# A change to a kernel

A Trainium2 kernel in raw Bass for eight cores. Each change is traced through the code before it is run; then its result is given, and at the end why.

## The inputs

From the reference program:

~~~python
kernel_name = 'mk_recurrent_d1_jaxref_4096_7d2f2f'
def setup_inputs(seed: int = 0):
    np.random.seed(seed)
    _w = jnp.asarray
    def _L0_attn_setup():
        import jax, jax.numpy as jnp
        import numpy as np
        B, T, H, S, F, G = (2, 2048, 4096, 1024, 9984, 6)
        GRAD_ORDER_MIN = 4
        THD = 2.5
        key = jax.random.key(seed)
        ks = jax.random.split(key, 9)
        sc = 0.02
        hidden_states = jax.random.normal(ks[0], (B, T, H), jnp.float32)
        up_w = jax.random.normal(ks[1], (S, H), jnp.float32) * sc
        gate_w = jax.random.normal(ks[2], (S, H), jnp.float32) / np.sqrt(H)
        local_point = jax.random.normal(ks[3], (S,), jnp.float32)
        local_approx_output = jax.random.normal(ks[4], (H, S), jnp.float32) * sc
        fuse_weight = jax.random.normal(ks[5], (H, S, G), jnp.float32) * sc
        discount_factor = jnp.asarray(np.cumsum(np.log(np.arange(1, G + 1, dtype=np.float64))), jnp.float32)
        ffn_gate_w = jax.random.normal(ks[6], (F, H), jnp.float32) * sc
        ffn_up_w = jax.random.normal(ks[7], (F, H), jnp.float32) * sc
        ffn_down_w = jax.random.normal(ks[8], (H, F), jnp.float32) * sc
        return {'hidden_states': hidden_states, 'up_w': up_w, 'gate_w': gate_w, 'local_point': local_point, 'local_approx_output': local_approx_output, 'fuse_weight': fuse_weight, 'discount_factor': discount_factor, 'ffn_gate_w': ffn_gate_w, 'ffn_up_w': ffn_up_w, 'ffn_down_w': ffn_down_w}
    _L0_attn_in = _L0_attn_setup()
    def _L0_ffn_setup():
        import jax, jax.numpy as jnp
        import numpy as np
        MAX_THRESHOLD = 1.0 / 8.0
        SCALING = 32.0 / 16.0
        key = jax.random.key(seed)
        ks = jax.random.split(key, 8)
        B_, S, D, O, E, R = (4, 2048, 4096, 4096, 8, 16)
        sd = 1.0 / np.sqrt(D)
        return {'x': jax.random.normal(ks[0], (B_, S, D), jnp.float32), 'W_base': jax.random.normal(ks[1], (O, D), jnp.float32) * sd, 'b_base': jax.random.normal(ks[2], (O,), jnp.float32) * 0.01, 'W_gate': jax.random.normal(ks[3], (E, D), jnp.float32) * sd, 'W_thr': jax.random.normal(ks[4], (1, D), jnp.float32) * sd, 'b_thr': jax.random.normal(ks[5], (1,), jnp.float32) * 0.01, 'A': jax.random.normal(ks[6], (E, R, D), jnp.float32) * sd, 'B': jax.random.normal(ks[7], (O,), jnp.float32)[None, :, None] * jnp.zeros((E, O, R), jnp.float32) + jax.random.normal(jax.random.fold_in(key, 7), (E, O, R), jnp.float32) * (1.0 / np.sqrt(R))}
    _L0_ffn_in = _L0_ffn_setup()
    _d = {
        "L0_attn_hidden_states": _L0_attn_in["hidden_states"],
        "L0_attn_up_w": _L0_attn_in["up_w"],
        "L0_attn_gate_w": _L0_attn_in["gate_w"],
        "L0_attn_local_point": _L0_attn_in["local_point"],
        "L0_attn_local_approx_output": _L0_attn_in["local_approx_output"],
        "L0_attn_fuse_weight": _L0_attn_in["fuse_weight"],
        "L0_attn_discount_factor": _L0_attn_in["discount_factor"],
        "L0_attn_ffn_gate_w": _L0_attn_in["ffn_gate_w"],
        "L0_attn_ffn_up_w": _L0_attn_in["ffn_up_w"],
        "L0_attn_ffn_down_w": _L0_attn_in["ffn_down_w"],
        "L0_ffn_W_base": _L0_ffn_in["W_base"],
        "L0_ffn_b_base": _L0_ffn_in["b_base"],
        "L0_ffn_W_gate": _L0_ffn_in["W_gate"],
        "L0_ffn_W_thr": _L0_ffn_in["W_thr"],
        "L0_ffn_b_thr": _L0_ffn_in["b_thr"],
        "L0_ffn_A": _L0_ffn_in["A"],
        "L0_ffn_B": _L0_ffn_in["B"],
    }
    _x0 = _d["L0_attn_hidden_states"]
    _d["L0_attn_hidden_states"] = jax.random.normal(jax.random.fold_in(jax.random.key(seed), 1), (4, 4096, 4096), dtype=_x0.dtype)
    del _x0
    return _d
~~~

## The kernel

This version passes the check below. Parts that the changes do not touch are left out, as marked.

~~~python
from contextlib import ExitStack
import numpy as np
import concourse.bass as bass
import concourse.mybir as mybir
from concourse.bass_utils import run_bass_kernel_spmd
F32 = mybir.dt.float32
BF16 = mybir.dt.bfloat16
AF = mybir.ActivationFunctionType
ALU = mybir.AluOpType
AX = mybir.AxisListType
NCORE = 8
H = 4096
EPS = 1e-5
UP = 103
U_MOE = 8
U_D = 9
U_G = 87
NU = 2 * UP
NE = 128
KP = 67
PH = ((0, 17), (17, 17), (34, 17), (51, 16))
PROD_BLK = (0, 1, 2, 3, 4, 5, 6)
DBLK = 8192
EBLK = 8704
BXW = 60928
RAWW = 8704
SW = 2176
X11, W22, Y21, Z12 = 0, 1, 2, 3
SEMS = ("CST", "MST", "MSI", "BTB", "RW0", "RW1", "SQ", "ST", "LA", "LV", "NX", "BS",
        "PR", "SU", "DL", "TP", "AB", "CB", "TS", "KT0", "KT1",
        "HL", "MT", "GT", "MV", "MA", "WT", "WH",
        "K4", "K1", "V3", "F0", "F2", "E1", "C1", "C2", "YR", "ZR", "XR", "WR",
        "GC", "GM", "DC", "DM", "SC", "SM", "OC", "OM", "LC", "LM", "FC", "FM", "PF")
def is8(U):
    return U < NU and U % UP < U_D
def pr(U, p):
    if U < NU:
        tp, u = divmod(U, UP)
        return tp * 730 + (8 * u if u <= U_D else 72 + 7 * (u - U_D)) + p + 1
    return 1460 + 7 * (U - NU) + p + 1
def su(U, i):
    return 5 * (so(U) - 1) + i + 1
def so(U):
    if U < NU:
        tp, u = divmod(U, UP)
        return tp * 94 + u - U_D + 1
    return 188 + U - NU + 1
def rw(U):
    return 16 * (U // 2 + 1)
def npair(U):
    return 16 if U < NU else PH[(U - NU) // 16 % 4][1]
def e_of(U):
    e = U - NU
    return e // 64, e // 16 % 4, e % 16
def final(U):
    return U >= NU and e_of(U)[1] == 3
def fo(U):
    tp, _, h = e_of(U)
    return tp * 16 + h + 1
def tpn(tp, sc, i):
    return 7 * (tp * 4 + sc) + i + 1
def cb(tp, sc, op, i):
    return 2 * (tp * 28 + sc * 7 + op) + i + 1
def kt_b(tp, sc, op):
    return tp * 67 + sc * 7 + op
def kt_d(tp, i):
    return tp * 67 + 28 + i
def stored(kt):
    return 16 * (kt // 2 + 1)
def nx(tp, j):
    return 2 * (tp * 16 + j + 1)
def s_done(tp, kp, h):
    return 16 * (tp * 16 + h + 1) if kp == 0 else 16 * (tp * 32 + (kp - 1) * 16 + h + 1)
def build():
    nc = bass.Bass("TRN2", target_bir_lowering=False)
    EI = dict(kind="ExternalInput")
    x_q = nc.dram_tensor("x_q", [2, 4, 128, 8192], F32, **EI)
    wx = nc.dram_tensor("wx", [UP, 128, 8192], F32, **EI)
    we = nc.dram_tensor("we", [16, 128, KP * 512], F32, **EI)
    btb = nc.dram_tensor("btb", [128, H], F32, **EI)
    cstd = nc.dram_tensor("cstd", [128, 16], F32, **EI)
    mstd = nc.dram_tensor("mstd", [128, 164], F32, **EI)
    indd = nc.dram_tensor("indd", [8, 128], F32, **EI)
    out_d = nc.dram_tensor("out", [2, 16, 128, 2048], F32, kind="ExternalOutput")
    kd = nc.dram_tensor("kd", [2, 4, 7, 128, EBLK], BF16, kind="Internal")
    g_d = nc.dram_tensor("g_d", [2, 16, 128, 2048], F32, kind="Internal")
    s_d = nc.dram_tensor("s_d", [2, 16, 128, 2048], F32, kind="Internal")
    bx = nc.alloc_sbuf_tensor("bx", [128, BXW], BF16)
    raw = nc.alloc_sbuf_tensor("raw", [128, 2 * RAWW], BF16)
    sums = nc.alloc_sbuf_tensor("sums", [128, 5 * SW], BF16)
    misc = nc.alloc_sbuf_tensor("misc", [128, 8464], F32)
    miscb = misc.bitcast(BF16)
    P0 = nc.alloc_psum_tensor("P0", [128, 2048], F32)
    P1 = nc.alloc_psum_tensor("P1", [128, 2048], F32)
    def f(a, n):
        return misc[:, a:a + n]
    def quads(buf0, q, n=1):
        return misc[:, buf0 + q * 512:buf0 + (q + n) * 512]
    CST = 8448
    neglp, eps_c, c_bc = 0, 8, 9
    TILE0 = 2 * 6656
    CROSS0 = 2 * 6144
    DEL, PP, QQ = 0, 2048, 4096
    VA, VB = f(0, 512), f(512, 512)
    SG = 2048
    LG, HH = 1024, 4096
    WTB = miscb[0:8, 2048:3072]
    SMALL = 1536
    WHB = 2 * 5120
    MST = 5632
    GTB = 2048
    STG, SLD, GLD = 1024, 3072, 5120
    ones = sums[:, 2048:2176]
    ident = f(MST, 128)
    ind = miscb[0:8, 2 * (MST + 164):2 * (MST + 164) + 128]
    sq = [miscb[:, k * 1024:(k + 1) * 1024] for k in range(4)]
    l_mean, l_var, l_r = f(2048, 1024), f(3072, 1024), f(5120, 1024)
    m_bf = miscb[:, 8192:9216]
    def cst(c):
        return misc[:, CST + c:CST + c + 1]
    def bias_g(c):
        return misc[:, MST + 128 + c:MST + 129 + c]
    def tile(par, b, n=1):
        if par:
            return bx[:, 57344 + b * 512:57344 + (b + n) * 512]
        return miscb[:, TILE0 + b * 512:TILE0 + (b + n) * 512]
    def tile3(par):
        if par:
            return bass.AP(bx, 57344, [[BXW, 128], [512, 7], [1, 512]])
        return bass.AP(miscb, TILE0, [[16928, 128], [512, 7], [1, 512]])
    def cross(par, q):
        if par:
            return raw[:, q * RAWW + 8192:q * RAWW + 8704]
        return miscb[:, CROSS0 + q * 512:CROSS0 + (q + 1) * 512]
    def cross2(par):
        if par:
            return bass.AP(raw, 8192, [[2 * RAWW, 128], [RAWW, 2], [1, 512]])
        return bass.AP(miscb, CROSS0, [[16928, 128], [512, 2], [1, 512]])
    def two(ap):
        return ap.rearrange("p (a b) -> p a b", a=2)
    def wq(U, q, j):
        o = (U % 2) * RAWW + j * 512 + q * 128
        return raw[:, o:o + 128]
    def wqs(U, q):
        n = npair(U)
        return bass.AP(raw, (U % 2) * RAWW + q * 128, [[2 * RAWW, 128], [512, n], [1, 128]])
    def sm(i, j):
        return sums[:, i * SW + j * 128:i * SW + (j + 1) * 128]
    def sms(i, n):
        return bass.AP(sums, i * SW, [[5 * SW, 128], [128, n], [1, 128]])
    def blk(U, b, j):
        o = b * (DBLK if U < NU else EBLK) + j * 512
        return bx[:, o:o + 512]
    def bxs(b, nb, j, nj):
        return bass.AP(bx, b * DBLK + j * 512, [[BXW, 128], [DBLK, nb], [1, nj * 512]])
    with ExitStack() as ctx:
        sem = {name: ctx.enter_context(nc.semaphore(name)) for name in SEMS}
        XL = [ctx.enter_context(nc.semaphore(f"XL{d}")) for d in range(16)]
        BL = [ctx.enter_context(nc.semaphore(f"BL{b}")) for b in range(7)]
        RW = (sem["RW0"], sem["RW1"])
        KT = (sem["KT0"], sem["KT1"])
        block = ctx.enter_context(nc.Block())
        @block.sync
        def _(sync):
            def store_tile(kt, tp, k):
                sync.wait_ge(sem["TS"], kt + 1)
                sync.dma_start(
                    out=kd[tp, k // 17, :, :, (k % 17) * 512:(k % 17) * 512 + 512].rearrange("b p c -> p b c"),
                    in_=tile3(kt % 2)).then_inc(KT[kt % 2], 16)
            def load_phase(ph, b):
                U = NU + 16 * ph
                sync.wait_ge(sem["PR"], pr(U - 1, b if ph else min(b + 1, 6)))
                if ph == 0 and b == 0:
                    sync.wait_ge(KT[0], stored(132))
                    sync.wait_ge(KT[1], stored(133))
                n = PH[ph % 4][1] * 512
                sync.dma_start(out=bx[:, b * EBLK:b * EBLK + n],
                               in_=kd[ph // 4, ph % 4, b, :, 0:n]).then_inc(BL[b], 16)
            def load_sg(U, part):
                tp, _, h = e_of(U)
                c = 1024 if part == "C" else 0
                sync.wait_ge(sem["S" + part], s_done(tp, 2, h))
                if fo(U) > 1:
                    sync.wait_ge(sem["F" + part], fo(U) - 1)
                sync.dma_start(out=f(SLD + c, 1024), in_=s_d[tp, h, :, c:c + 1024]).then_inc(sem["L" + part], 16)
                sync.dma_start(out=f(GLD + c, 1024), in_=g_d[tp, h, :, c:c + 1024]).then_inc(sem["L" + part], 16)
            sync.dma_start(out=f(CST, 16), in_=cstd[:, :]).then_inc(sem["CST"], 16)
            for tp in range(2):
                for sc in range(4):
                    for op in range(7):
                        store_tile(kt_b(tp, sc, op), tp, op * 4 + sc)
                sync.wait_ge(sem["TP"], tpn(tp, 3, 6))
                sync.wait_ge(sem["CB"], cb(tp, 3, 6, 1))
                sync.dma_start(out=f(MST, 164), in_=mstd[:, :]).then_inc(sem["MST"], 16)
                for i in range(39):
                    if tp == 0 and 2 <= i < 34:
                        tq, j = divmod(i - 2, 16)
                        sync.dma_start(
                            out=out_d[tq, j, :, :].rearrange("p (q c) -> p q c", q=4),
                            in_=x_q[tq, :, :, j * 512:(j + 1) * 512].rearrange("q p c -> p q c")
                        ).then_inc(sem["PF"], 16)
                    store_tile(kt_d(tp, i), tp, 28 + i)
                for j in range(16):
                    U = tp * UP + U_G + j
                    sync.wait_ge(sem["YR"], so(U))
                    sync.wait_ge(sem["ZR"], so(U))
                    sync.dma_start(out=g_d[tp, j, :, 1024:2048], in_=f(GTB + 1024, 1024)).then_inc(sem["GC"], 16)
                    sync.wait_ge(sem["XR"], so(U))
                    sync.wait_ge(sem["WR"], so(U))
                    sync.dma_start(out=g_d[tp, j, :, 0:1024], in_=f(GTB, 1024)).then_inc(sem["GM"], 16)
            for b in range(7):
                load_phase(0, b)
            sync.wait_ge(sem["GC"], 512)
            sync.wait_ge(sem["GM"], 512)
            for e in range(NE):
                U = NU + e
                tp, kp, h = e_of(U)
                last = h == 15 and e + 1 < NE
                nxt = e + 1 < NE and final(U + 1)
                if nxt:
                    load_sg(U + 1, "C")
                if last:
                    for b in range(5):
                        load_phase(e // 16 + 1, b)
                if kp == 0:
                    sync.wait_ge(sem["YR"], so(U))
                    sync.wait_ge(sem["ZR"], so(U))
                    sync.dma_start(out=s_d[tp, h, :, 1024:2048], in_=f(STG + 1024, 1024)).then_inc(sem["DC"], 16)
                if last:
                    for b in range(5, 7):
                        load_phase(e // 16 + 1, b)
                if nxt:
                    load_sg(U + 1, "M")
                if kp == 0:
                    sync.wait_ge(sem["C1"], so(U))
                    sync.wait_ge(sem["C2"], so(U))
                    sync.dma_start(out=s_d[tp, h, :, 0:1024], in_=f(STG, 1024)).then_inc(sem["DM"], 16)
        @block.gpsimd
        def _(gpsimd):
            def load_w(U):
                if U >= NU + NE:
                    return
                if U >= 2:
                    if is8(U - 2):
                        gpsimd.wait_ge(sem["PR"], pr(U - 2, 7))
                    else:
                        gpsimd.wait_ge(sem["PR"], pr(U - 2, 1))
                        gpsimd.wait_ge(sem["SU"], su(U - 2, 4))
                if U < NU:
                    src, n = wx[U % UP, :, :], 8192
                else:
                    tp, kp, h = e_of(U)
                    src, n = we[h, :, PH[kp][0] * 512:(PH[kp][0] + PH[kp][1]) * 512], PH[kp][1] * 512
                o = (U % 2) * RAWW
                gpsimd.dma_start(out=raw[:, o:o + n], in_=src).then_inc(RW[U % 2], 16)
            def load_x(tp, d):
                q, g = 2 * (d // 8) + d % 2, d % 8 // 2
                if tp:
                    gpsimd.wait_ge(sem["PR"], pr(UP - 1, 6 if q >= 2 else 4))
                o = (3 + q) * DBLK + g * 2048
                gpsimd.dma_start(out=bx[:, o:o + 2048],
                                 in_=x_q[tp, q, :, g * 2048:(g + 1) * 2048]).then_inc(XL[d], 16)
            for tp in range(2):
# ... lines 264 to 268 left out
                for u in range(UP):
                    U = tp * UP + u
                    load_w(U + 2)
                    if u == U_D:
                        gpsimd.wait_ge(sem["MST"], 16 * (tp + 1))
                        gpsimd.dma_start(out=ind, in_=indd[:, :]).then_inc(sem["MSI"], 16)
                    if u == U_D + 40:
                        gpsimd.wait_ge(sem["WH"], 2 * (tp + 1))
                        gpsimd.dma_start(out=miscb[:, 2048:4096], in_=btb[:, 0:2048]).then_inc(sem["BTB"], 16)
                        gpsimd.dma_start(out=miscb[:, 8192:10240], in_=btb[:, 2048:4096]).then_inc(sem["BTB"], 16)
                if tp == 0:
                    for d in range(16):
                        load_x(1, d)
            gpsimd.wait_ge(sem["PF"], 512)
            for e in range(NE):
                U = NU + e
                tp, kp, h = e_of(U)
                load_w(U + 2)
                if kp == 1 or kp == 2:
                    gpsimd.wait_ge(sem["YR"], so(U))
                    gpsimd.wait_ge(sem["ZR"], so(U))
                    name = "DC" if kp == 1 else "SC"
                    gpsimd.wait_ge(sem[name], s_done(tp, kp - 1, h))
                    gpsimd.dma_start(out=s_d[tp, h, :, 1024:2048], in_=f(STG + 1024, 1024),
                                     accum_op=ALU.add).then_inc(sem["SC"], 16)
                    gpsimd.wait_ge(sem["C1"], so(U))
                    gpsimd.wait_ge(sem["C2"], so(U))
                    name = "DM" if kp == 1 else "SM"
                    gpsimd.wait_ge(sem[name], s_done(tp, kp - 1, h))
                    gpsimd.dma_start(out=s_d[tp, h, :, 0:1024], in_=f(STG, 1024),
                                     accum_op=ALU.add).then_inc(sem["SM"], 16)
                if kp == 3:
                    gpsimd.wait_ge(sem["FC"], fo(U))
                    gpsimd.dma_start(out=out_d[tp, h, :, 1024:2048], in_=f(STG + 1024, 1024),
                                     accum_op=ALU.add).then_inc(sem["OC"], 16)
                    gpsimd.wait_ge(sem["FM"], fo(U))
                    gpsimd.dma_start(out=out_d[tp, h, :, 0:1024], in_=f(STG, 1024),
                                     accum_op=ALU.add).then_inc(sem["OM"], 16)
            gpsimd.wait_ge(sem["OC"], 512)
            gpsimd.wait_ge(sem["OM"], 512)
        @block.tensor
        def _(tensor):
            def bank(P, q):
                return P[:, q * 512:(q + 1) * 512]
            def product(U, P, q, lhs, b, start):
                n = npair(U)
                if U >= NU and (U - NU) % 16 == 0:
                    tensor.wait_ge(BL[b], 16 * ((U - NU) // 16 + 1))
                for j in range(n):
                    mm = tensor.matmul(bank(P, q), lhs(j), blk(U, b, j), start=start and j == 0,
                                       stop=j == n - 1, skip_group_check=not start)
                mm.then_inc(sem["PR"], 1)
            def seven(U):
                n = so(U)
                tensor.wait_ge(RW[U % 2], rw(U))
                if n > 1:
                    tensor.wait_ge(sem["YR"], n - 1)
                product(U, P0, Y21, lambda j: wq(U, 3, j), 0, True)
                if n > 1:
                    tensor.wait_ge(sem["ZR"], n - 1)
                product(U, P0, Z12, lambda j: wq(U, 0, j), 1, True)
                tensor.wait_ge(sem["SU"], su(U, 0))
                if n > 1:
# ... lines 332 to 334 left out
                tensor.wait_ge(sem["K4"], n)
                product(U, P0, Y21, lambda j: sm(1, j), 3, False)
                tensor.wait_ge(sem["SU"], su(U, 2))
                tensor.wait_ge(sem["V3"], n)
                product(U, P0, Z12, lambda j: sm(2, j), 4, False)
                if U < NU and U % UP >= U_G:
                    g_adds(U, n)
                tensor.wait_ge(sem["SU"], su(U, 3))
                if U < NU and U % UP == U_D:
                    tensor.wait_ge(sem["BS"], 16 * (U // UP + 1))
                tensor.wait_ge(sem["K1"], n)
                product(U, P0, X11, lambda j: sm(3, j), 5, False)
                moe = U < NU and U % UP >= U_G
                if moe:
                    j, tp = U % UP - U_G, U // UP
                    tensor.wait_ge(sem["E1"], n)
                    tensor.matmul(bank(P0, Z12), btile(j), whq(1), start=False, stop=True,
                                  skip_group_check=True)
                tensor.wait_ge(sem["SU"], su(U, 4))
# ... lines 354 to 358 left out
            def btile(c):
                o = 2048 + c * 128 if c < 16 else 8192 + (c - 16) * 128
                return miscb[:, o:o + 128]
            def whq(t):
                return miscb[:, WHB + t * 512:WHB + (t + 1) * 512]
            def g_adds(U, n):
                j, tp = U % UP - U_G, U // UP
                tensor.wait_ge(sem["BTB"], 32 * (tp + 1))
                tensor.wait_ge(sem["F2"], n)
                tensor.matmul(bank(P0, Y21), btile(j + 16), whq(0), start=False, stop=True,
                              skip_group_check=True)
                tensor.wait_ge(sem["K1"], n)
                tensor.matmul(bank(P0, X11), btile(j), whq(0), start=False, stop=True,
                              skip_group_check=True)
            def eight(U, P, by_pair):
                steps = ((X11, 0, 3), (Z12, 0, 6), (Y21, 2, 3), (W22, 2, 6),
                         (X11, 1, 5), (Z12, 1, 4), (Y21, 3, 5), (W22, 3, 4))
                tensor.wait_ge(RW[U % 2], rw(U))
                if by_pair:
                    for j in range(16):
                        tensor.wait_ge(sem["NX"], nx(U // UP, j))
                        for p, (q, w, b) in enumerate(steps):
                            mm = tensor.matmul(bank(P, q), wq(U, w, j), blk(U, b, j), start=p < 4 and j == 0,
                                               stop=p >= 4 and j == 15)
                            if j == 15:
                                mm.then_inc(sem["PR"], 1)
# ... lines 385 to 387 left out
            for tp in range(2):
# ... lines 389 to 405 left out
                for sc in range(4):
                    U = tp * UP + 2 * sc
# ... lines 408 to 422 left out
                for u in range(U_D, U_G):
                    seven(tp * UP + u)
                    if u == U_D + 3:
                        tensor.wait_ge(sem["HL"], 4 * (tp + 1))
                        tensor.wait_ge(sem["MST"], 16 * (tp + 1))
                        for t in range(8):
                            mm = tensor.transpose(P1[:, t * 12:t * 12 + 9],
                                                  misc[0:9, LG + t * 128:LG + (t + 1) * 128], ident[0:9, 0:9])
                        mm.then_inc(sem["MT"], 1)
                    if u == U_D + 5:
# ... lines 433 to 450 left out
        def _(vector):
            def bank(P, q, n=1):
                return P[:, q * 512:(q + n) * 512]
            def wsum(U, i):
                if U >= NU + NE:
                    return
                n = npair(U)
                if i == 0:
                    vector.wait_ge(RW[U % 2], rw(U))
                a, b, op = ((0, 3, ALU.add), (2, 3, ALU.add), (0, 1, ALU.add),
                            (1, 3, ALU.subtract), (2, 0, ALU.subtract))[i]
                if not is8(U - 1):
                    vector.wait_ge(sem["PR"], pr(U - 1, 2 + i))
                vector.tensor_tensor(sms(i, n), wqs(U, a), wqs(U, b), op).then_inc(sem["SU"], 1)
            def tile_sums(kt):
                par = kt % 2
                vector.tensor_tensor(two(tile(par, 0, 2)), cross2(par), two(tile(par, 3, 2)), ALU.subtract)
                vector.tensor_tensor(tile(par, 2), tile(par, 3), tile(par, 4), ALU.add)
                vector.tensor_tensor(tile(par, 5), cross(par, 0), tile(par, 4), ALU.add)
                vector.tensor_tensor(tile(par, 6), cross(par, 1), tile(par, 3), ALU.add).then_inc(sem["TS"], 1)
            def power_sums(tp, sc, op):
                vector.wait_ge(sem["CB"], cb(tp, sc, op, 1))
                tile_sums(kt_b(tp, sc, op))
            def powers(tp, sc):
                d, P, Q = f(DEL, 2048), f(PP, 2048), f(QQ, 2048)
                U = tp * UP + 2 * sc
# ... lines 477 to 507 left out
            def sgq(q, n=1):
                return quads(SG, q, n)
            def seven(U):
                n, fin = so(U), final(U)
                down = U >= NU
                up = (not down) and U_D <= U % UP < U_G and (U % UP - U_D) % 2 == 1
                ahead = U + 1 if U + 1 != UP else NU + NE
                kt = kt_d(U // UP, (U % UP - U_D) // 2) if up else 0
                par = kt % 2
                vector.wait_ge(sem["PR"], pr(U, 1))
                vector.wait_ge(sem["K4"], n)
                vector.tensor_tensor(VA, bank(P0, Z12), VA, ALU.add).then_inc(sem["V3"], 1)
                wsum(ahead, 0)
                vector.wait_ge(sem["V3"], n)
                vector.wait_ge(sem["K1"], n)
                vector.tensor_tensor(VB, VB, VA, ALU.add).then_inc(sem["F0"], 1)
                vector.wait_ge(sem["PR"], pr(U, 3))
                vector.wait_ge(sem["F0"], n)
                vector.tensor_tensor(VB, VB, bank(P0, Y21), ALU.subtract).then_inc(sem["F2"], 1)
                if up:
                    vector.wait_ge(sem["YR"], n - 1)
                    vector.tensor_tensor(cross(par, 0), bank(P0, Y21), sgq(2), ALU.mult).then_inc(sem["YR"], 1)
                if fin:
                    vector.wait_ge(sem["LC"], 32 * fo(U))
                    if fo(U) % 16 == 1:
                        vector.wait_ge(sem["SC"], s_done(e_of(U)[0], 2, 15))
                    else:
                        vector.wait_ge(sem["OC"], 16 * (fo(U) - 1))
                    vector.tensor_tensor(quads(STG, 2), bank(P0, Y21), quads(SLD, 2), ALU.add).then_inc(sem["YR"], 1)
                wsum(ahead, 1)
                vector.wait_ge(sem["PR"], pr(U, 4))
                vector.tensor_tensor(VA, VA, bank(P0, Z12), ALU.subtract).then_inc(sem["E1"], 1)
                if up:
                    vector.wait_ge(sem["ZR"], n - 1)
                    vector.tensor_tensor(cross(par, 1), bank(P0, Z12), sgq(3), ALU.mult).then_inc(sem["ZR"], 1)
                if fin:
                    vector.tensor_tensor(quads(STG, 3), bank(P0, Z12), quads(SLD, 3), ALU.add).then_inc(sem["ZR"], 1)
                    vector.wait_ge(sem["YR"], n)
                    vector.wait_ge(sem["ZR"], n)
                    vector.tensor_tensor(quads(STG, 2, 2), quads(STG, 2, 2), quads(GLD, 2, 2),
                                         ALU.mult).then_inc(sem["FC"], 1)
                wsum(ahead, 2)
                vector.wait_ge(sem["PR"], pr(U, 5))
                vector.wait_ge(sem["E1"], n)
                if down and not fin:
                    if U > NU:
                        stage_free(U, "M")
                    vector.tensor_tensor(quads(STG, 0), bank(P0, X11), VA, ALU.add).then_inc(sem["C1"], 1)
                else:
                    vector.tensor_tensor(VA, bank(P0, X11), VA, ALU.add).then_inc(sem["C1"], 1)
                if up:
                    vector.wait_ge(sem["C1"], n)
                    if kt >= 2:
                        vector.wait_ge(KT[par], stored(kt - 2))
                    vector.tensor_tensor(tile(par, 3), VA, sgq(0), ALU.mult).then_inc(sem["XR"], 1)
                if fin:
                    vector.wait_ge(sem["LM"], 32 * fo(U))
                    vector.wait_ge(sem["C1"], n)
                    stage_free(U, "M")
                    vector.tensor_tensor(quads(STG, 0), VA, quads(SLD, 0), ALU.add).then_inc(sem["XR"], 1)
                wsum(ahead, 3)
                vector.wait_ge(sem["PR"], pr(U, 6))
                vector.wait_ge(sem["F2"], n)
                if down and not fin:
                    vector.tensor_tensor(quads(STG, 1), bank(P0, W22), VB, ALU.add).then_inc(sem["C2"], 1)
                else:
                    vector.tensor_tensor(VB, bank(P0, W22), VB, ALU.add).then_inc(sem["C2"], 1)
                if up:
                    vector.wait_ge(sem["C2"], n)
                    vector.tensor_tensor(tile(par, 4), VB, sgq(1), ALU.mult).then_inc(sem["WR"], 1)
                    vector.wait_ge(sem["WR"], n)
                    vector.wait_ge(sem["XR"], n)
                    vector.wait_ge(sem["YR"], n)
                    vector.wait_ge(sem["ZR"], n)
                    tile_sums(kt)
                if fin:
                    vector.wait_ge(sem["C2"], n)
                    vector.tensor_tensor(quads(STG, 1), VB, quads(SLD, 1), ALU.add).then_inc(sem["WR"], 1)
                    vector.wait_ge(sem["WR"], 188 + fo(U))
                    vector.tensor_tensor(quads(STG, 0, 2), quads(STG, 0, 2), quads(GLD, 0, 2),
                                         ALU.mult).then_inc(sem["FM"], 1)
                wsum(ahead, 4)
            def stage_free(U, part):
                tp, kp, h = e_of(U - 1)
                if kp == 3:
                    vector.wait_ge(sem["O" + part], 16 * fo(U - 1))
                else:
                    name = ("S" if kp else "D") + part
                    vector.wait_ge(sem[name], s_done(tp, kp, h))
            def softmax(tp):
                o = SMALL
                def bc(a):
                    return bass.AP(misc, a, [[8464, 128], [1, 8], [0, 8]])
                def m3(a):
                    return bass.AP(misc, a, [[8464, 128], [8, 8], [1, 8]])
                gt = bass.AP(misc, o, [[8464, 128], [9, 8], [1, 8]])
                ex, wt = m3(o + 96), m3(o + 160)
                mx, ws, rws, sg, mk = o + 224, o + 232, o + 240, o + 248, o + 256
                n0, a0 = 12 * tp, 3 * tp
                vector.wait_ge(sem["MA"], a0 + 1)
                vector.reduce_max(f(mx, 8), gt, axis=AX.X).then_inc(sem["MV"], 1)
# ... lines 609 to 617 left out
                vector.wait_ge(sem["MV"], n0 + 5)
                vector.scalar_tensor_tensor(ex, bc(sg), -0.125, ex, ALU.mult, ALU.add).then_inc(sem["MV"], 1)
                vector.wait_ge(sem["MV"], n0 + 6)
                vector.tensor_scalar_max(ex, ex, 0.0).then_inc(sem["MV"], 1)
# ... lines 622 to 625 left out
                vector.wait_ge(sem["MV"], n0 + 9)
                vector.tensor_tensor(f(ws, 8), f(ws, 8), f(mk, 8), ALU.add).then_inc(sem["MV"], 1)
                vector.wait_ge(sem["MV"], n0 + 10)
                vector.reciprocal(f(rws, 8), f(ws, 8)).then_inc(sem["MV"], 1)
                vector.wait_ge(sem["MV"], n0 + 11)
                vector.tensor_tensor(wt, ex, bc(rws), ALU.mult).then_inc(sem["MV"], 1)
            for tp in range(2):
# ... lines 633 to 656 left out
                for q in range(4):
                    vector.tensor_tensor(bxs(2, 1, 4 * q, 4), bxs(3, 1, 4 * q, 4), bxs(4, 1, 4 * q, 4),
                                         ALU.add).then_inc(sem["BS"], 1)
                for sc in range(4):
                    powers(tp, sc)
                vector.wait_ge(sem["PR"], pr(tp * UP + U_MOE, 7))
                for q in range(4):
                    vector.tensor_tensor(bxs(5, 1, 4 * q, 4), bxs(5, 1, 4 * q, 4), bxs(4, 1, 4 * q, 4),
                                         ALU.add).then_inc(sem["BS"], 1)
                for q in range(4):
                    vector.tensor_tensor(bxs(6, 1, 4 * q, 4), bxs(6, 1, 4 * q, 4), bxs(3, 1, 4 * q, 4),
                                         ALU.add).then_inc(sem["BS"], 1)
                for u in range(U_D, UP):
                    seven(tp * UP + u)
# ... lines 671 to 681 left out
        def _(scalar):
            def bank(P, q, n=1):
                return P[:, q * 512:(q + n) * 512]
            def cast(tp, sc, op):
                kt = kt_b(tp, sc, op)
                par = kt % 2
                src = (P0, f(PP, 2048), f(QQ, 2048))[0 if op == 0 else 2 - op % 2]
                kw = dict(scale=cst(c_bc + op - 1)) if op else {}
                scalar.wait_ge(sem["TP"], tpn(tp, sc, (0, 0, 1, 2, 3, 5, 6)[op]))
                if kt >= 2:
                    scalar.wait_ge(KT[par], stored(kt - 2))
                scalar.activation(tile(par, 3, 2), src[:, 0:1024], AF.Copy, **kw).then_inc(sem["CB"], 1)
                if kt >= 2:
                    scalar.wait_ge(sem["TS"], kt - 1)
                scalar.activation(cross2(par), two(src[:, 1024:2048]), AF.Copy, **kw).then_inc(sem["CB"], 1)
            def seven(U):
                n, u, tp = so(U), U % UP, U // UP
                down = U >= NU
                scalar.wait_ge(sem["PR"], pr(U, 0))
                if down and U > NU:
                    va_free(U - 1)
                elif n > 1:
                    scalar.wait_ge(sem["XR"], n - 1)
                scalar.activation(VA, bank(P0, Y21), AF.Copy).then_inc(sem["K4"], 1)
                scalar.wait_ge(sem["PR"], pr(U, 2))
                if down and U > NU:
                    vb_free(U - 1)
                elif n > 1:
                    scalar.wait_ge(sem["WR"], n - 1)
                scalar.activation(VB, bank(P0, X11), AF.Copy).then_inc(sem["K1"], 1)
                if down:
                    if not final(U):
                        scalar.wait_ge(sem["F2"], n)
                        if U > NU:
                            stage_free(U)
                        else:
                            scalar.wait_ge(sem["GC"], 512)
                            scalar.wait_ge(sem["GM"], 512)
                        scalar.activation(quads(STG, 2), bank(P0, Y21), AF.Copy).then_inc(sem["YR"], 1)
                        scalar.wait_ge(sem["E1"], n)
                        scalar.activation(quads(STG, 3), bank(P0, Z12), AF.Copy).then_inc(sem["ZR"], 1)
                elif u >= U_G:
                    j = u - U_G
# ... lines 725 to 728 left out
                    if k:
                        scalar.wait_ge(sem["GC"], 16 * k)
                    scalar.activation(quads(GTB, 2), bank(P0, Y21), AF.Silu,
                                      bias=bias_g(j + 16)).then_inc(sem["YR"], 1)
                    scalar.wait_ge(sem["C1"], n)
                    if k:
                        scalar.wait_ge(sem["GM"], 16 * k)
                    scalar.activation(quads(GTB, 0), VA, AF.Silu, bias=bias_g(j)).then_inc(sem["XR"], 1)
                    scalar.wait_ge(sem["PR"], pr(U, 6))
                    scalar.activation(quads(GTB, 3), bank(P0, Z12), AF.Silu, bias=bias_g(j)).then_inc(sem["ZR"], 1)
                    scalar.wait_ge(sem["C2"], n)
                    scalar.activation(quads(GTB, 1), VB, AF.Silu, bias=bias_g(j + 16)).then_inc(sem["WR"], 1)
                elif (u - U_D) % 2 == 0:
                    scalar.wait_ge(sem["F2"], n)
                    if n > 1:
                        scalar.wait_ge(sem["YR"], n - 1)
                    scalar.activation(quads(SG, 2), bank(P0, Y21), AF.Silu).then_inc(sem["YR"], 1)
                    scalar.wait_ge(sem["E1"], n)
                    if n > 1:
                        scalar.wait_ge(sem["ZR"], n - 1)
                    scalar.activation(quads(SG, 3), bank(P0, Z12), AF.Silu).then_inc(sem["ZR"], 1)
                    scalar.wait_ge(sem["C1"], n)
                    scalar.activation(quads(SG, 0), VA, AF.Silu).then_inc(sem["XR"], 1)
                    scalar.wait_ge(sem["C2"], n)
                    scalar.activation(quads(SG, 1), VB, AF.Silu).then_inc(sem["WR"], 1)
            def va_free(U):
                if final(U):
                    scalar.wait_ge(sem["XR"], 188 + fo(U))
                else:
                    scalar.wait_ge(sem["C1"], so(U))
            def vb_free(U):
                if final(U):
                    scalar.wait_ge(sem["WR"], 188 + fo(U))
                else:
                    scalar.wait_ge(sem["C2"], so(U))
            def stage_free(U):
                tp, kp, h = e_of(U - 1)
                if kp == 3:
                    scalar.wait_ge(sem["OC"], 16 * fo(U - 1))
                else:
                    name = "SC" if kp else "DC"
                    scalar.wait_ge(sem[name], s_done(tp, kp, h))
            scalar.wait_ge(sem["CST"], 16)
            scalar.activation(f(CST + c_bc, 6), f(CST + c_bc, 6), AF.Exp, scale=-1.0).then_inc(sem["LA"], 1)
            for tp in range(2):
                if tp:
                    for name in ("XR", "YR", "ZR", "WR"):
                        scalar.wait_ge(sem[name], so(UP - 1))
                    scalar.wait_ge(sem["GC"], 256)
                    scalar.wait_ge(sem["GM"], 256)
                for ht in range(32):
                    m, j = divmod(ht, 16)
                    if j % 4 == 0:
                        for t in range(2):
# ... lines 783 to 792 left out
                for sc in range(4):
                    U = tp * UP + 2 * sc
                    if sc:
                        scalar.wait_ge(sem["TP"], tpn(tp, sc - 1, 6))
                    for p, q in ((4, X11), (5, Z12), (6, Y21), (7, W22)):
                        scalar.wait_ge(sem["PR"], pr(U, p))
                        scalar.activation(quads(DEL, q), bank(P1, q), AF.Identity,
                                          bias=cst(neglp + (sc if q in (X11, Z12) else sc + 4))).then_inc(sem["DL"], 1)
                    for op in range(5):
                        cast(tp, sc, op)
# ... lines 803 to 807 left out
                U = tp * UP + U_MOE
# ... lines 809 to 811 left out
                scalar.wait_ge(sem["PR"], pr(U, 5))
                scalar.activation(f(HH + 512, 512), bank(P1, Z12), AF.Copy).then_inc(sem["HL"], 1)
                scalar.wait_ge(sem["PR"], pr(U, 6))
                scalar.activation(misc[0:9, LG:LG + 512], P1[0:9, 1024:1536], AF.Copy).then_inc(sem["HL"], 1)
                scalar.wait_ge(sem["PR"], pr(U, 7))
                scalar.activation(misc[0:9, LG + 512:LG + 1024], P1[0:9, 512:1024], AF.Copy).then_inc(sem["HL"], 1)
                for u in range(U_D, UP):
                    seven(tp * UP + u)
# ... lines 820 to 854 left out
    def units(w):
        m, k = w.shape[0] // 256, w.shape[1] // 256
        return w.reshape(2, m, 128, 2, k, 128).transpose(1, 5, 4, 0, 3, 2).reshape(m, 128, k * 512)
# ... lines 858 to 892 left out
def kernel(**inputs):
    shared, xq = host_prep(inputs)
    nc = build()
    in_maps = [dict(shared, x_q=xq[c]) for c in range(NCORE)]
    res = run_bass_kernel_spmd(nc, in_maps, core_ids=list(range(NCORE)))
    out = np.empty((NCORE, 2, 2, 512, 2, 16, 128), np.float32)
    for c in range(NCORE):
        oc = np.asarray(res.results[c]["out"], np.float32).reshape(2, 16, 128, 4, 512)
        for q, (fh, th) in enumerate(((0, 0), (1, 1), (1, 0), (0, 1))):
            out[c, :, th, :, fh] = oc[:, :, :, q, :].transpose(0, 3, 1, 2)
    return out.reshape(4, 4096, 4096)
~~~

## The check

Each version is built for the chip and then run in the instruction-level simulator with its race detector on. The run must end, and the outputs must be finite and agree with the reference within bounds. A version can fail by a data race, a semaphore race, a deadlock, NaN or inf, wrong values, a read of memory that it has not written, or a refusal by the build. The simulator fills memory that was never written with NaN and refuses most reads of bytes that still belong to an earlier tile.

## Change 1, to the kernel above

~~~diff
--- before.py
+++ after.py
@@ -30,7 +30,7 @@
         "PR", "SU", "DL", "TP", "AB", "CB", "TS", "KT0", "KT1",
         "HL", "MT", "GT", "MV", "MA", "WT", "WH",
         "K4", "K1", "V3", "F0", "F2", "E1", "C1", "C2", "YR", "ZR", "XR", "WR",
-        "GC", "GM", "DC", "DM", "SC", "SM", "OC", "OM", "LC", "LM", "FC", "FM", "PF")
+        "GC", "GM", "DC", "DM", "SC", "SM", "OC0", "OM0", "OC1", "OM1", "LSC0", "LSM0", "LSC1", "LSM1", "LGC", "LGM", "FC", "FM", "PF")
 def is8(U):
     return U < NU and U % UP < U_D
 def pr(U, p):
@@ -110,6 +110,8 @@
     MST = 5632
     GTB = 2048
     STG, SLD, GLD = 1024, 3072, 5120
+    def res(U):
+        return STG if e_of(U)[2] % 2 else SLD
     ones = sums[:, 2048:2176]
     ident = f(MST, 128)
     ind = miscb[0:8, 2 * (MST + 164):2 * (MST + 164) + 128]
@@ -176,14 +178,20 @@
                 n = PH[ph % 4][1] * 512
                 sync.dma_start(out=bx[:, b * EBLK:b * EBLK + n],
                                in_=kd[ph // 4, ph % 4, b, :, 0:n]).then_inc(BL[b], 16)
-            def load_sg(U, part):
+            def load_s(U, part):
                 tp, _, h = e_of(U)
                 c = 1024 if part == "C" else 0
-                sync.wait_ge(sem["S" + part], s_done(tp, 2, h))
+                sync.wait_ge(sem["S" + part], s_done(tp, 2, h if h != 1 else 15))
+                if fo(U) > 2 and h != 1:
+                    name = "O" + part + str(h % 2)
+                    sync.wait_ge(sem[name], 16 * ((fo(U) - 1) // 2))
+                sync.dma_start(out=f(res(U) + c, 1024), in_=s_d[tp, h, :, c:c + 1024]).then_inc(sem["LS" + part + str(h % 2)], 16)
+            def load_g(U, part):
+                tp, _, h = e_of(U)
+                c = 1024 if part == "C" else 0
                 if fo(U) > 1:
                     sync.wait_ge(sem["F" + part], fo(U) - 1)
-                sync.dma_start(out=f(SLD + c, 1024), in_=s_d[tp, h, :, c:c + 1024]).then_inc(sem["L" + part], 16)
-                sync.dma_start(out=f(GLD + c, 1024), in_=g_d[tp, h, :, c:c + 1024]).then_inc(sem["L" + part], 16)
+                sync.dma_start(out=f(GLD + c, 1024), in_=g_d[tp, h, :, c:c + 1024]).then_inc(sem["LG" + part], 16)
             sync.dma_start(out=f(CST, 16), in_=cstd[:, :]).then_inc(sem["CST"], 16)
             for tp in range(2):
                 for sc in range(4):
@@ -218,7 +226,9 @@
                 last = h == 15 and e + 1 < NE
                 nxt = e + 1 < NE and final(U + 1)
                 if nxt:
-                    load_sg(U + 1, "C")
+                    load_s(U + 1, "C")
+                    load_s(U + 1, "M")
+                    load_g(U + 1, "C")
                 if last:
                     for b in range(5):
                         load_phase(e // 16 + 1, b)
@@ -230,7 +240,7 @@
                     for b in range(5, 7):
                         load_phase(e // 16 + 1, b)
                 if nxt:
-                    load_sg(U + 1, "M")
+                    load_g(U + 1, "M")
                 if kp == 0:
                     sync.wait_ge(sem["C1"], so(U))
                     sync.wait_ge(sem["C2"], so(U))
@@ -299,13 +309,13 @@
                                      accum_op=ALU.add).then_inc(sem["SM"], 16)
                 if kp == 3:
                     gpsimd.wait_ge(sem["FC"], fo(U))
-                    gpsimd.dma_start(out=out_d[tp, h, :, 1024:2048], in_=f(STG + 1024, 1024),
-                                     accum_op=ALU.add).then_inc(sem["OC"], 16)
+                    gpsimd.dma_start(out=out_d[tp, h, :, 1024:2048], in_=f(res(U) + 1024, 1024),
+                                     accum_op=ALU.add).then_inc(sem["OC" + str(h % 2)], 16)
                     gpsimd.wait_ge(sem["FM"], fo(U))
-                    gpsimd.dma_start(out=out_d[tp, h, :, 0:1024], in_=f(STG, 1024),
-                                     accum_op=ALU.add).then_inc(sem["OM"], 16)
-            gpsimd.wait_ge(sem["OC"], 512)
-            gpsimd.wait_ge(sem["OM"], 512)
+                    gpsimd.dma_start(out=out_d[tp, h, :, 0:1024], in_=f(res(U), 1024),
+                                     accum_op=ALU.add).then_inc(sem["OM" + str(h % 2)], 16)
+            for name in ("OC0", "OC1", "OM0", "OM1"):
+                gpsimd.wait_ge(sem[name], 256)
         @block.tensor
         def _(tensor):
             def bank(P, q):
@@ -528,12 +538,10 @@
                     vector.wait_ge(sem["YR"], n - 1)
                     vector.tensor_tensor(cross(par, 0), bank(P0, Y21), sgq(2), ALU.mult).then_inc(sem["YR"], 1)
                 if fin:
-                    vector.wait_ge(sem["LC"], 32 * fo(U))
-                    if fo(U) % 16 == 1:
-                        vector.wait_ge(sem["SC"], s_done(e_of(U)[0], 2, 15))
-                    else:
-                        vector.wait_ge(sem["OC"], 16 * (fo(U) - 1))
-                    vector.tensor_tensor(quads(STG, 2), bank(P0, Y21), quads(SLD, 2), ALU.add).then_inc(sem["YR"], 1)
+                    name = "LSC1" if e_of(U)[2] % 2 else "LSC0"
+                    vector.wait_ge(sem[name], 16 * ((fo(U) + 1) // 2))
+                    vector.tensor_tensor(quads(res(U), 2), bank(P0, Y21), quads(res(U), 2),
+                                         ALU.add).then_inc(sem["YR"], 1)
                 wsum(ahead, 1)
                 vector.wait_ge(sem["PR"], pr(U, 4))
                 vector.tensor_tensor(VA, VA, bank(P0, Z12), ALU.subtract).then_inc(sem["E1"], 1)
@@ -541,10 +549,12 @@
                     vector.wait_ge(sem["ZR"], n - 1)
                     vector.tensor_tensor(cross(par, 1), bank(P0, Z12), sgq(3), ALU.mult).then_inc(sem["ZR"], 1)
                 if fin:
-                    vector.tensor_tensor(quads(STG, 3), bank(P0, Z12), quads(SLD, 3), ALU.add).then_inc(sem["ZR"], 1)
+                    vector.tensor_tensor(quads(res(U), 3), bank(P0, Z12), quads(res(U), 3),
+                                         ALU.add).then_inc(sem["ZR"], 1)
+                    vector.wait_ge(sem["LGC"], 16 * fo(U))
                     vector.wait_ge(sem["YR"], n)
                     vector.wait_ge(sem["ZR"], n)
-                    vector.tensor_tensor(quads(STG, 2, 2), quads(STG, 2, 2), quads(GLD, 2, 2),
+                    vector.tensor_tensor(quads(res(U), 2, 2), quads(res(U), 2, 2), quads(GLD, 2, 2),
                                          ALU.mult).then_inc(sem["FC"], 1)
                 wsum(ahead, 2)
                 vector.wait_ge(sem["PR"], pr(U, 5))
@@ -561,10 +571,10 @@
                         vector.wait_ge(KT[par], stored(kt - 2))
                     vector.tensor_tensor(tile(par, 3), VA, sgq(0), ALU.mult).then_inc(sem["XR"], 1)
                 if fin:
-                    vector.wait_ge(sem["LM"], 32 * fo(U))
+                    name = "LSM1" if e_of(U)[2] % 2 else "LSM0"
+                    vector.wait_ge(sem[name], 16 * ((fo(U) + 1) // 2))
                     vector.wait_ge(sem["C1"], n)
-                    stage_free(U, "M")
-                    vector.tensor_tensor(quads(STG, 0), VA, quads(SLD, 0), ALU.add).then_inc(sem["XR"], 1)
+                    vector.tensor_tensor(quads(res(U), 0), VA, quads(res(U), 0), ALU.add).then_inc(sem["XR"], 1)
                 wsum(ahead, 3)
                 vector.wait_ge(sem["PR"], pr(U, 6))
                 vector.wait_ge(sem["F2"], n)
@@ -582,15 +592,17 @@
                     tile_sums(kt)
                 if fin:
                     vector.wait_ge(sem["C2"], n)
-                    vector.tensor_tensor(quads(STG, 1), VB, quads(SLD, 1), ALU.add).then_inc(sem["WR"], 1)
+                    vector.tensor_tensor(quads(res(U), 1), VB, quads(res(U), 1), ALU.add).then_inc(sem["WR"], 1)
+                    vector.wait_ge(sem["LGM"], 16 * fo(U))
                     vector.wait_ge(sem["WR"], 188 + fo(U))
-                    vector.tensor_tensor(quads(STG, 0, 2), quads(STG, 0, 2), quads(GLD, 0, 2),
+                    vector.tensor_tensor(quads(res(U), 0, 2), quads(res(U), 0, 2), quads(GLD, 0, 2),
                                          ALU.mult).then_inc(sem["FM"], 1)
                 wsum(ahead, 4)
             def stage_free(U, part):
                 tp, kp, h = e_of(U - 1)
                 if kp == 3:
-                    vector.wait_ge(sem["O" + part], 16 * fo(U - 1))
+                    name = "O" + part + "1"
+                    vector.wait_ge(sem[name], 8 * fo(U - 1))
                 else:
                     name = ("S" if kp else "D") + part
                     vector.wait_ge(sem[name], s_done(tp, kp, h))
@@ -764,7 +776,7 @@
             def stage_free(U):
                 tp, kp, h = e_of(U - 1)
                 if kp == 3:
-                    scalar.wait_ge(sem["OC"], 16 * fo(U - 1))
+                    scalar.wait_ge(sem["OC1"], 8 * fo(U - 1))
                 else:
                     name = "SC" if kp else "DC"
                     scalar.wait_ge(sem[name], s_done(tp, kp, h))
~~~

### Trace

1. The hunks, in order.
- `SEMS`: OC, OM, LC, LM give way to OC0/1, OM0/1, LSC0/1, LSM0/1, LGC, LGM.
- `res(U)`: STG (misc 1024..3071) for odd h, SLD (3072..5119) for even h.
- `load_sg` splits into `load_s` (s_d into res) and `load_g` (g_d into GLD, 5120..7167).
- The sync e-loop moves both s loads and the C half of g to its head; g's M half stays late.
- gpsimd: output accumulates read res(U) and signal by parity; four closing waits of 256.
- vector `seven`: the final adds and multiplies work in place in res(U), with new load waits; the OC, SC and `stage_free` waits go.
- Both `stage_free` helpers: after a final unit they wait OC1/OM1 at 8*fo.

2. Semaphores and names. The list has 12+9+7+12+19 = 59 names, plus 16 XL and 7 BL, or 82; the Trainium skill's overview gives 256 hardware semaphores per NeuronCore. Every printed use of a removed name has been replaced. `res` in `kernel` is local to another function. The partly omitted parts (eight, host_prep, powers, seven, softmax) are not judged. No allocation grows.

3. Load counts. The vector waits `16 * ((fo(U) + 1) // 2)`.
- tp 0: h=0 has fo 1 and waits LSC0 16; h=1 has fo 2 and waits LSC1 16; h=2 waits 32 on LSC0; h=3 waits 32 on LSC1.
- tp 1: h=0 has fo 17 and waits 144, which is eight earlier even loads plus this one. h=1 has fo 18 and also waits 144 on LSC1.
- Last: fo 32 waits 16*16 = 256.
Each equals the loads issued up to this unit. LSM follows the same numbers, and LGC/LGM count 16 per unit against `16 * fo(U)`.

4. Can an s load overwrite res before the previous output DMA has read it? The guard is `16 * ((fo(U) - 1) // 2)`. For h=2, fo 3, it is 16 on OC0, so h=0 has left SLD. For h=3, fo 4, it is 16 on OC1, so h=1 has left STG. For tp 1 h=0 it is 128, all eight even outputs of tp 0. For fo 31 and 32 it is 240, meaning 8+7 outputs of that parity. Both halves have their own O semaphore, and an output follows FC or FM, so it also follows the vector's in-place work. The guard is exact.

5. h=1 takes no O guard. STG was last used there by kp=2, h=15, whose accumulates read it. `s_done(tp, 2, h if h != 1 else 15)` waits SC (and SM for the M half) at 16*(tp*32+32): 512 for tp 0 and 1024 for tp 1, the full total. The accumulate follows YR/ZR or C1/C2, so the scalar and vector writes are covered too. In tp 1 the odd outputs of tp 0 must also be finished: `stage_free` at the first unit of tp 1 waits OC1 and OM1 at 8*16 = 128, exactly eight odd outputs, before any later STG write. The value 15 also covers s_d row 1.

6. Does h=0 load into SLD while something still lives there? In tp 0 the old code loaded SLD at the same kp=2, h=15 iteration, with the same SC wait for C. The M load now comes earlier, so its bytes need a check: the down units use VA/VB (0..1023), STG and, in finals, SLD and GLD. Earlier SG and GTB (2048..4095) users finish before the down phases: GC and GM at 512 are awaited by sync before the e-loop, and those stores follow YR, ZR, XR and WR. TILE0 begins at f32 6656, beyond SLD. In tp 1 step 4's 128 applies. Nothing remains in those bytes.

7. s_d rows. Reads of row h wait SC/SM at 16*(tp*32+16+h+1), but row 1 at the full total of step 5. Could a later accumulate fill the count before row h has landed? The DMA pages of the Trainium skill warn that two in-flight DMAs sharing a semaphore can satisfy a wait early. Here the scalar's `stage_free(U)` waits for the preceding unit's full SC before refilling STG, and the vector's does so for SM; only one accumulate per part is in flight.

8. The same question for the new semaphores. OC0 increments for h and h+2: the second follows the load for h+2, which waited for the first. OC1 across the tp boundary is ordered by the 128 of step 5. LSC0's next load follows the output that followed the vector's wait. LGC's load waits `FC >= fo(U)-1`, and FC is signalled after the vector waited for the previous LGC; LGM likewise through FM. Outputs of neighbouring units can now overlap, but they carry different parities and write different out_d rows.

9. Removed vector waits. Old OC/SC guarded STG's C half, `stage_free` its M half, and 32*fo guarded s and g together. The first two are now carried by the load itself (steps 4 and 5). LSC is waited before quad 2, covering quads 2 and 3; LSM before quad 0, covering quads 0 and 1. GLD is first read at the FC multiply, after LGC, and at the FM multiply, after LGM. The in-place adds finish before the multiply: YR and ZR at n for C; XR precedes WR on the vector queue, whose strict FIFO the PSUM page states. FIFO alone says nothing of visibility of quad 0, though.

10. Following that last point: the multiply waits WR at 188+fo. The quad 0 add comes earlier on the same in-order engine, with a wsum, the C2 add and the waited quad 1 add between. The vector page's measured stale-read hazard concerns consecutive operations and disappears with one intervening operation. The XR-then-WR structure precedes this change. No new unordered read follows.

11. Deadlock. At final U with h from 1 to 14, sync waits O of U-1, which needs only FC/FM(U-1) and gpsimd's U-1 iteration. Then load_g C waits FC(U), whose loads were issued in the previous sync iteration; load_g M waits FM(U), likewise supplied. For h=0 the M load waits SM of kp=2, h=0, long past, so load_phase behind it is not held. After tp 0 h=15, `nxt` is false. No cycle appears.

12. Closing counts and operands. There are sixteen even and sixteen odd finals, so each O semaphore ends at 256. Vector adds read PSUM plus f32 SBUF, with exact in-place output and one PSUM input; the multiplies read two SBUF inputs starting at partition 0. PSUM release through YR, ZR, C1 and C2 keeps one increment per final unit.

13. Weighing. No fault was found. The riskiest access is the h=1 load into STG, the old staging buffer; `s_done(tp, 2, h if h != 1 else 15)` closes it for both halves, and the OC1/OM1 waits of 8*fo close the return to staging. A pass is forecast, with the remaining doubt on omitted lines and the race detector's strictness.

Verdict before the run: it passes the check (chance of passing: 88 in 100).

### Result

The version passed the check. It also gave the right result on a Trainium2 chip.

## Why change 1 passed

A near version failed with a semaphore race:

~~~text
SemaphoreRace: DVE (I-54802) waits for semaphore $148 LSC >= 32, which can be met by SP (I-708) (incremented it to 32) and also by SP (I-717) (incremented it to 48): on hardware the wait may pass after either.
~~~

From that version to this one (the hunks that bear on the fault; 2 others are left out):

~~~diff
--- before.py
+++ after.py
@@ -31,5 +31,5 @@
         "HL", "MT", "GT", "MV", "MA", "WT", "WH",
         "K4", "K1", "V3", "F0", "F2", "E1", "C1", "C2", "YR", "ZR", "XR", "WR",
-        "GC", "GM", "DC", "DM", "SC", "SM", "OC", "OM", "LSC", "LSM", "LGC", "LGM", "FC", "FM", "PF")
+        "GC", "GM", "DC", "DM", "SC", "SM", "OC0", "OM0", "OC1", "OM1", "LSC0", "LSM0", "LSC1", "LSM1", "LGC", "LGM", "FC", "FM", "PF")
 def is8(U):
     return U < NU and U % UP < U_D
@@ -184,6 +184,7 @@
                 sync.wait_ge(sem["S" + part], s_done(tp, 2, h if h != 1 else 15))
                 if fo(U) > 2 and h != 1:
-                    sync.wait_ge(sem["O" + part], 16 * (fo(U) - 2))
-                sync.dma_start(out=f(res(U) + c, 1024), in_=s_d[tp, h, :, c:c + 1024]).then_inc(sem["LS" + part], 16)
+                    name = "O" + part + str(h % 2)
+                    sync.wait_ge(sem[name], 16 * ((fo(U) - 1) // 2))
+                sync.dma_start(out=f(res(U) + c, 1024), in_=s_d[tp, h, :, c:c + 1024]).then_inc(sem["LS" + part + str(h % 2)], 16)
             def load_g(U, part):
                 tp, _, h = e_of(U)
@@ -310,10 +311,10 @@
                     gpsimd.wait_ge(sem["FC"], fo(U))
                     gpsimd.dma_start(out=out_d[tp, h, :, 1024:2048], in_=f(res(U) + 1024, 1024),
-                                     accum_op=ALU.add).then_inc(sem["OC"], 16)
+                                     accum_op=ALU.add).then_inc(sem["OC" + str(h % 2)], 16)
                     gpsimd.wait_ge(sem["FM"], fo(U))
                     gpsimd.dma_start(out=out_d[tp, h, :, 0:1024], in_=f(res(U), 1024),
-                                     accum_op=ALU.add).then_inc(sem["OM"], 16)
-            gpsimd.wait_ge(sem["OC"], 512)
-            gpsimd.wait_ge(sem["OM"], 512)
+                                     accum_op=ALU.add).then_inc(sem["OM" + str(h % 2)], 16)
+            for name in ("OC0", "OC1", "OM0", "OM1"):
+                gpsimd.wait_ge(sem[name], 256)
         @block.tensor
         def _(tensor):
@@ -538,5 +539,6 @@
                     vector.tensor_tensor(cross(par, 0), bank(P0, Y21), sgq(2), ALU.mult).then_inc(sem["YR"], 1)
                 if fin:
-                    vector.wait_ge(sem["LSC"], 16 * fo(U))
+                    name = "LSC1" if e_of(U)[2] % 2 else "LSC0"
+                    vector.wait_ge(sem[name], 16 * ((fo(U) + 1) // 2))
                     vector.tensor_tensor(quads(res(U), 2), bank(P0, Y21), quads(res(U), 2),
                                          ALU.add).then_inc(sem["YR"], 1)
@@ -570,5 +572,6 @@
                     vector.tensor_tensor(tile(par, 3), VA, sgq(0), ALU.mult).then_inc(sem["XR"], 1)
                 if fin:
-                    vector.wait_ge(sem["LSM"], 16 * fo(U))
+                    name = "LSM1" if e_of(U)[2] % 2 else "LSM0"
+                    vector.wait_ge(sem[name], 16 * ((fo(U) + 1) // 2))
                     vector.wait_ge(sem["C1"], n)
                     vector.tensor_tensor(quads(res(U), 0), VA, quads(res(U), 0), ALU.add).then_inc(sem["XR"], 1)
~~~

The easiest place to break is counting two result loads that may be in flight together. With `res(U)` alternating between STG and SLD, sync can issue the load for fo 3 once fo 1's output is done, without anything making it follow the vector's wait for fo 2's load or that load's completion.

The near version counted every C load on one LSC and waited `16 * fo(U)`. The message reports the result: `LSC >= 32` can be met by I-708, which takes it to 32, and by I-717, which takes it to 48. These are likely the loads for fo 2 and fo 3. The second increment is not counted by the wait, and it is ordered neither after the wait nor after the increments that the wait counts. The Trainium skill's DMA page gives the hardware reason: with a shared semaphore, a later DMA's early engine completions can fill the count.

Here `"LS" + part + str(h % 2)` puts fo 3 on LSC0 and leaves LSC1 for fo 2. The next LSC1 load, fo 4, waits for OC1 at 16, so it follows fo 2's output, which follows FC and therefore the vector's LSC1 wait. fo 18 takes no O guard, but its SC wait of 1024 places it after fo 16. LSM likewise. OC and OM are split for the same reason, since two outputs may now overlap; no run showed a race on those.

The trace in hindsight. The forecast was right. Step 8 decided it: "LSC0's next load follows the output that followed the vector's wait", with the counts of steps 3 and 4, which recount correctly. It argued this for LSC0 only; the LSC1 load for fo 18, which skips the O guard, is ordered by step 5's SC total of 1024, a link the trace did not draw.

Step 1 is false where it "moves both s loads and the C half of g to its head": the C loads of s and g already stood there, and only the M load of s moved. Step 10's "with a wsum" fails at the last unit, where `wsum` returns at once; the C2 and quad 1 adds still intervene. Step 12's "Vector adds read PSUM plus f32 SBUF" holds for quads 2 and 3 only: the quad 0 and quad 1 adds read VA or VB and `res(U)`, two SBUF inputs, which both start at partition 0, so nothing turns on it.

Step 13 ranked the h=1 load as riskiest, while the near run shows the load count was. The pass settles its doubt about the race detector.

To carry over. When a staging buffer is doubled so that a second DMA load may start before the consumer has waited for the first, check that each increment a wait does not count is ordered after that wait or after the increments it counts, for example by giving each buffer its own semaphore.
